# A change to a kernel

A Trainium2 kernel in Tile for eight cores. Each change is traced through the code before it is run; then its result is given, and at the end why.

## The inputs

From the reference program:

~~~python
kernel_name = 'mk_decoder_postln_d1_seqx_r8_0b9aef'
~~~

The reference program's inputs, by name, type and shape, before any split over the cores:

~~~text
x: bfloat16 [16, 256, 128]
ctx_1024: bfloat16 [16, 1601, 128]
L0_attn_Wr: bfloat16 [128, 128]
L0_attn_Wk: bfloat16 [128, 128]
L0_attn_Wv: bfloat16 [128, 128]
L0_attn_Wo: bfloat16 [128, 128]
L0_attn_decay: bfloat16 [128]
L0_attn_ln_w: bfloat16 [128]
L0_xattn_Wq: bfloat16 [128, 1024]
L0_xattn_bq: bfloat16 [1024]
L0_xattn_Wk: bfloat16 [128, 1024]
L0_xattn_bk: bfloat16 [1024]
L0_xattn_Wv: bfloat16 [128, 1024]
L0_xattn_bv: bfloat16 [1024]
L0_xattn_Wo: bfloat16 [1024, 128]
L0_xattn_bo: bfloat16 [128]
L0_ffn_Wr: bfloat16 [128, 8]
L0_ffn_W1: bfloat16 [8, 128, 512]
L0_ffn_W2: bfloat16 [8, 512, 128]
~~~

## The kernel

This version passes the check below. Parts that the changes do not touch are left out, as marked.

~~~python
import ml_dtypes
import numpy as np
from concourse import mybir
import concourse.bass as bass
AF = mybir.ActivationFunctionType
OP = mybir.AluOpType
AX = mybir.AxisListType
BF = mybir.dt.bfloat16
F32 = mybir.dt.float32
U32 = mybir.dt.uint32
I32 = mybir.dt.int32
PSUM = bass.MemoryType.PSUM
P = 128
NU = 4
NCH = 13
H = 16
E = 8
# ... lines 18 to 23 left out
def kernel(tc, ins, outs):
# ... lines 25 to 27 left out
    bf_np = np.concatenate([ident_np, np.triu(np.ones((P, P), np.float32), 1)], axis=1).astype(ml_dtypes.bfloat16)
    consts_np = np.concatenate([ident_np, np.tile(np.arange(E, dtype=np.float32)[None], (P, 1))], axis=1)
    lower_np = np.repeat((np.arange(8)[None, :] < np.arange(8)[:, None]).astype(np.float32), E, axis=1)
# ... lines 31 to 34 left out
    with ExitStack() as es:
        sb = es.enter_context(tc.tile_pool(name="sb", bufs=1))
        wk = es.enter_context(tc.tile_pool(name="wk", bufs=2))
        ep = es.enter_context(tc.tile_pool(name="ep", bufs=8))
        hp = es.enter_context(tc.tile_pool(name="hp", bufs=4))
        psS = es.enter_context(tc.tile_pool(name="psS", bufs=2, space=PSUM))
        psO = es.enter_context(tc.tile_pool(name="psO", bufs=1, space=PSUM))
        psM = es.enter_context(tc.tile_pool(name="psM", bufs=3, space=PSUM))
        pid = nc.sync.partition_id()
        cvec = sb.tile([P, 2], BF, name="cvec")
        nc.sync.dma_start(out=cvec[:, 0:1], in_=ins["L0_attn_decay"][:].rearrange("(p o) -> p o", o=1))
        wa = sb.tile([P, 4, P], BF, name="wa")
        bfc = sb.tile([P, 2 * P], BF, name="bfc")
        nc.scalar.dma_start(out=wa[:, 0, :], in_=ins["L0_attn_Wk"][:, :])
        nc.scalar.dma_start(out=wa[:, 1, :], in_=ins["L0_attn_Wv"][:, :])
        nc.scalar.dma_start(out=wa[:, 2, :], in_=ins["L0_attn_Wr"][:, :])
        nc.scalar.dma_start(out=bfc[:], in_=bf_d[:, :])
        pid = nc.sync.partition_id()
        xs = sb.tile([P, NU, P], BF, name="xs")
# ... lines 54 to 60 stand in the diff
            t = sb.tile([P, NCH, P], BF, name=f"cn{b}")
            nc.gpsimd.memset(t[64:128, 12, :], 0.0)
            cn.append(t)
        def load_ctx(b):
            nc.sync.dma_start(
                out=cn[b][:, 0:12, :],
                in_=ins["ctx_1024"][bass.ds(pid + 8 * b, 1), 0:1536, :].rearrange("o (p j) d -> p (o j) d", j=12),
            )
            nc.sync.dma_start(
                out=cn[b][0:65, 12, :],
                in_=ins["ctx_1024"][bass.ds(pid + 8 * b, 1), 1536:1601, :].rearrange("o p d -> p (o d)"),
# ... lines 72 to 78 left out
        wr = sb.tile([P, E], BF, name="wr")
        consts = sb.tile([P, P + E], F32, name="consts")
        lower = sb.tile([P, 64], F32, name="lower")
        w1 = sb.tile([P, E, 512], BF, name="w1")
        w2 = sb.tile([P, E, 4, P], BF, name="w2")
        load_x(0)
        nc.sync.dma_start(out=wa[:, 3, :], in_=ins["L0_attn_Wo"][:, :])
        nc.sync.dma_start(out=wq[:], in_=ins["L0_xattn_Wq"][:, :])
        nc.sync.dma_start(out=wkk[:], in_=ins["L0_xattn_Wk"][:, :])
        nc.sync.dma_start(out=cvec[:, 1:2], in_=ins["L0_attn_ln_w"][:].rearrange("(p o) -> p o", o=1))
        load_ctx(0)
        with nc.allow_non_contiguous_dma(reason="bias columns"):
            nc.sync.dma_start(out=bqv[:, 0:8], in_=ins["L0_xattn_bq"][:].rearrange("(c p) -> p c", p=P))
        nc.sync.dma_start(out=wv[:], in_=ins["L0_xattn_Wv"][:, :])
# ... lines 93 to 103 left out
        identb = bfc[:, 0:P]
        ub = bfc[:, P:2 * P]
# ... lines 106 to 110 left out
        onesb = sb.tile([P, P], BF, name="onesb")
# ... lines 112 to 121 left out
        mhalf = sb.tile([P, 4], F32, name="mhalf")
        nc.gpsimd.memset(mhalf[:], -0.5)
        zf = sb.tile([P, 256], F32, name="zf")
        nc.gpsimd.memset(zf[:], 0.0)
        xT = sb.tile([P, NU * P], BF, name="xT")
        def x_turn(b):
            pt = psM.tile([P, 1024], BF, tag="m", name="pt")
            for k in range(2):
                nc.tensor.transpose(pt[:, k * P:(k + 1) * P], xs[:, 2 * b + k, :], identb)
            nc.vector.tensor_copy(xT[:, b * 256:b * 256 + 256], pt[:, 0:256])
        asum = sb.tile([P, 4], F32, name="asum")
        s4 = sb.tile([P, 4], F32, name="s4")
        hs = sb.tile([P, 8], F32, name="hs")
        wq3 = sb.tile([P, 4, P], BF, name="wq3")
        waT = sb.tile([P, 4, P], BF, name="waT")
        def tern_scale(i0, i1):
            nc.vector.tensor_reduce(out=asum[:, i0:i1], in_=wa[:, i0:i1, :], axis=AX.X, op=OP.add, apply_absolute_value=True)
            nc.vector.tensor_scalar(s4[:, i0:i1], asum[:, i0:i1], 1.0 / 128, 1e-5, OP.mult, OP.max)
            nc.vector.tensor_scalar(hs[:, i0:i1], s4[:, i0:i1], 0.5, None, OP.mult)
            nc.vector.tensor_scalar(hs[:, 4 + i0:4 + i1], s4[:, i0:i1], -0.5, None, OP.mult)
        def tern(i):
            neg = wk.tile([P, P], BF, tag="neg", name="neg")
            nc.vector.tensor_scalar(neg[:], wa[:, i, :], hs[:, 4 + i:5 + i], None, OP.is_lt)
            nc.vector.scalar_tensor_tensor(wq3[:, i, :], wa[:, i, :], hs[:, i:i + 1], neg[:], OP.is_gt, OP.subtract)
        def tern_turn(i0, i1, pool=psM, tag="m"):
            pt = pool.tile([P, 1024], BF, tag=tag, name="pt")
            for i in range(i0, i1):
                nc.tensor.transpose(pt[:, i * P:(i + 1) * P], wq3[:, i, :], identb)
            return pt
        def tern_put(pt, i0, i1):
            nc.vector.tensor_copy(waT[:, i0:i1, :].rearrange("p a b -> p (a b)"), pt[:, i0 * P:i1 * P])
        dec = sb.tile([P, 1], F32, name="dec")
        decc = sb.tile([P, 1], F32, name="decc")
        dth = sb.tile([P, 1], F32, name="dth")
        gs = sb.tile([P, 256], F32, name="gs")
        nc.vector.memset(gs[:, 0:1], 1e10)
        skv = sb.tile([P, 1], F32, name="skv")
        lnwf = sb.tile([P, 1], F32, name="lnwf")
        sobc = sb.tile([P, P], F32, name="sobc")
        def decay_th():
            nc.scalar.activation(dth[:], cvec[:, 0:1], AF.Tanh, scale=0.5)
# ... lines 163 to 204 stand in the diff
            mv = wk.tile([P, 2], F32, tag="mv", name="mv")
            nc.vector.bn_aggr(mv[:], st6[:])
            rstd = wk.tile([P, 1], F32, tag="rstd", name="rstd")
            ve = wk.tile([P, 1], F32, tag="ve", name="ve")
            nc.vector.tensor_scalar(ve[:], mv[:, 1:2], 1e-5, None, OP.add)
            nc.gpsimd.tensor_tensor(rstd[:], ve[:], mhalf[:, 0:1], OP.pow)
            if mid:
                mid()
            for d in dst:
                nc.vector.tensor_scalar(d, src, mv[:, 0:1], rstd[:], OP.subtract, OP.mult)
        x1 = [sb.tile([P, P], F32, name=f"x1_{u}") for u in range(NU)]
        x1y = [sb.tile([P, P], F32, name=f"x1y_{u}") for u in range(NU)]
        x1T = [sb.tile([P, P], BF, name=f"x1T_{u}") for u in range(NU)]
        x1bs = {}
        def attn_out(u, mid1=None, mid2=None):
            pa = psM.tile([P, 512], F32, tag="m", name="pa")
            nc.tensor.matmul(pa[:, P:P + 1], lhsT=zsq[u][:], rhs=meanb[:], start=True, stop=False)
            nc.tensor.matmul(pa[:, 0:P], lhsT=zhi[u][:], rhs=waT[:, 3, :], start=False, stop=True)
            ms = wk.tile([P, 1], F32, tag="ms", name="ms")
            nc.vector.tensor_scalar(ms[:], pa[:, P:P + 1], 1e-6, None, OP.add)
            rr = wk.tile([P, 1], F32, tag="rr", name="rr")
            nc.gpsimd.tensor_tensor(rr[:], ms[:], mhalf[:, 0:1], OP.pow)
            if mid1:
                mid1()
            t1 = wk.tile([P, P], F32, tag="t1", name="t1")
            nc.vector.scalar_tensor_tensor(t1[:], pa[:, 0:P], rr[:], sobc[:], OP.mult, OP.mult)
            t2 = wk.tile([P, P], F32, tag="t2", name="t2")
            nc.vector.tensor_tensor(t2[:], t1[:], xs[:, u, :], OP.add)
            x1b = wk.tile([P, P], BF, tag="x1b", name="x1b")
            layernorm([x1b[:], x1[u][:]], t2[:], "a", mid2)
            x1bs[u] = x1b
        def attn_turn(u):
            p2 = psM.tile([P, 1024], BF, tag="m", name="p2")
            nc.tensor.transpose(p2[:, 0:P], x1bs[u][:], identb)
            nc.vector.tensor_copy(x1T[u][:], p2[:, 0:P])
        wqT = sb.tile([P, 8, P], BF, name="wqT")
        def wq_turn():
            pt = psS.tile([P, 2048], BF, tag="sc", name="pt")
# ... lines 243 to 245 left out
        def wk_turn():
            pt = psS.tile([P, 2048], BF, tag="sc", name="pt")
# ... lines 248 to 255 left out
            pa4 = psS.tile([P, 1024], F32, tag="sc", name="pa4")
# ... lines 257 to 262 left out
        def make_A_half(c):
            pa2 = psM.tile([P, 512], F32, tag="m", name="pa2")
# ... lines 265 to 271 left out
        def make_qbias():
            pb = psM.tile([P, 512], F32, tag="m", name="pb")
# ... lines 274 to 276 left out
        cT = [sb.tile([P, NCH * P], BF, name=f"cT{b}") for b in range(2)]
        V = [[sb.tile([P, H, 65], BF, name=f"V{b}_{j}") for j in range(NCH)] for b in range(2)]
        for b in range(2):
            for j in range(NCH):
# ... lines 281 to 285 left out
        def ctx_T(b, part, eng):
            j0, j1 = ((0, 7), (7, 13))[part]
            p3 = psM.tile([P, 1024], BF, tag="m", name="p3")
            for j in range(j0, j1):
                nc.tensor.transpose(p3[:, (j - j0) * P:(j - j0 + 1) * P], cn[b][:, j, :], identb)
            if eng == "act":
                nc.scalar.copy(cT[b][:, j0 * P:j1 * P], p3[:, 0:(j1 - j0) * P])
            else:
                nc.vector.tensor_copy(cT[b][:, j0 * P:j1 * P], p3[:, 0:(j1 - j0) * P])
        def ctx_T_all(b):
            p3 = psS.tile([P, 2048], BF, tag="sc", name="p3")
# ... lines 297 to 303 stand in the diff
            dst = V[b][j][:, hh * 8:(hh + 1) * 8, 0:64]
            if eng == "act":
                nc.scalar.copy(dst, src)
            else:
                nc.vector.tensor_copy(dst, src)
        ybias = sb.tile([P, P], F32, name="ybias")
        yrow = sb.tile([1, P], F32, name="yrow")
        def make_yrow():
            pby = psM.tile([P, 512], F32, tag="m", name="pby")
            for c in range(8):
                nc.tensor.matmul(pby[0:1, 0:P], lhsT=bqv[:, 8 + c:9 + c], rhs=wo[:, c, :], start=(c == 0), stop=False)
            nc.tensor.matmul(pby[0:1, 0:P], lhsT=onesb[0:1, 0:1], rhs=bo[:], start=False, stop=True)
            nc.vector.tensor_copy(yrow[:], pby[0:1, 0:P])
        def make_ybias():
            pby = psM.tile([P, 512], F32, tag="m", name="pby")
            nc.tensor.matmul(pby[:, 0:P], lhsT=onesf[0:1, :], rhs=yrow[:], start=True, stop=True)
            nc.vector.tensor_copy(ybias[:], pby[:, 0:P])
        def x1_bias(u):
            nc.gpsimd.tensor_tensor(x1y[u][:], x1[u][:], ybias[:], OP.add)
        den = sb.tile([P, NU, H], F32, name="den")
        x2 = [sb.tile([P, P], F32, name=f"x2_{u}") for u in range(NU)]
# ... lines 325 to 331 stand in the diff
        def finish_group(u, g, po):
            osb = wk.tile([P, 260], F32, tag="osb", name="osb")
            nc.vector.tensor_copy(osb[:], po[:, 0:260])
            o4 = osb[:].rearrange("p (h d) -> p h d", d=65)
            rd = wk.tile([P, 4], F32, tag="rd", name="rd")
            nc.vector.reciprocal(rd[:], o4[:, :, 64])
            ob = wk.tile([P, 4, 64], BF, tag="ob", name="ob")
            nc.vector.tensor_tensor(ob[:], o4[:, :, 0:64], rd[:].unsqueeze(2).to_broadcast([P, 4, 64]), OP.mult)
            nc.gpsimd.tensor_copy(den[:, u, 4 * g:4 * g + 4], o4[:, :, 64])
            obs[u, g] = ob
        def turn_group(u, g):
            ob = obs.pop((u, g))
            p4 = psM.tile([P, 1024], BF, tag="m", name="p4")
            for k in range(2):
                nc.tensor.transpose(p4[:, k * P:(k + 1) * P], ob[:, 2 * k:2 * k + 2, :].rearrange("p a b -> p (a b)"), identb)
            nc.vector.tensor_copy(OTs[u][:, 2 * g:2 * g + 2, :].rearrange("p a b -> p (a b)"), p4[:, 0:2 * P])
        qTs, OTs, xTbs = {}, {}, {}
        def qgroup(u, g):
            if g == 0:
                qTs[u] = wk.tile([P, H, P], BF, tag="qT", name="qT")
            pq = psM.tile([P, 512], F32, tag="m", name="pq")
            for k in range(4):
                nc.tensor.matmul(pq[:, k * P:(k + 1) * P], lhsT=aw[:, 4 * g + k, :], rhs=x1T[u][:], start=(k == 0), stop=(k == 3))
            nc.vector.tensor_tensor(
                qTs[u][:, 4 * g:4 * g + 4, :], pq[:].rearrange("p (a b) -> p a b", a=4),
                qbias[:, 4 * g:4 * g + 4].unsqueeze(2).to_broadcast([P, 4, P]), OP.add,
            )
        pos = {}
        def scores(u, i, between):
            b = u // 2
            S = psS.tile([P, 1024], F32, tag="sc", name="S")
            bus = (2 * i, 2 * i + 1)
            for k, bu in enumerate(bus):
                g, j = divmod(bu, NCH)
# ... lines 366 to 371 left out
            Et = ep.tile([P, 1024], BF, tag="E", name="Et")
            nc.scalar.activation(Et[:], S[:], AF.Exp, scale=0.125)
            return [(u, Et, k, bu) for k, bu in enumerate(bus)]
        def av(item):
            u, Et, k, bu = item
# ... lines 377 to 390 left out
        def post(u):
            py = psM.tile([P, 512], F32, tag="m", name="py")
            for c in range(8):
                nc.tensor.matmul(py[:, 0:P], lhsT=OTs[u][:, c, :], rhs=wo[:, c, :], start=(c == 0), stop=(c == 7))
            t2 = wk.tile([P, P], F32, tag="t2", name="t2")
            nc.vector.tensor_tensor(t2[:], py[:, 0:P], x1y[u][:], OP.add)
            layernorm([x2[u][:]], t2[:], "x")
        xTfs = {}
        def x2_turn(u):
            p5 = psM.tile([P, 512], F32, tag="m", name="p5")
            nc.tensor.transpose(p5[:, 0:P], x2[u][:], identf)
            xTf = wk.tile([P, P], F32, tag="xTf", name="xTf")
            nc.vector.tensor_copy(xTf[:], p5[:, 0:P])
            xTb = wk.tile([P, P], BF, tag="xTb", name="xTb")
            nc.vector.tensor_copy(xTb[:], xTf[:])
            xTbs[u], xTfs[u] = xTb, xTf
        rts = {}
        def route(u):
            xTf = xTfs[u]
            p6 = psM.tile([P, 512], F32, tag="m", name="p6")
            nc.tensor.matmul(p6[:, 0:E], lhsT=xTf[:], rhs=wrf[:], start=True, stop=True)
            lg = wk.tile([P, E], F32, tag="lg", name="lg")
            nc.vector.tensor_copy(lg[:], p6[:, 0:E])
            m8 = wk.tile([P, E], F32, tag="m8", name="m8")
            nc.vector.max(m8[:], lg[:])
            i8 = wk.tile([P, E], U32, tag="i8", name="i8")
            nc.vector.max_index(i8[:], m8[:], lg[:])
            fi = wk.tile([P, 1], F32, tag="fi", name="fi")
            nc.vector.tensor_copy(fi[:], i8[:, 0:1])
            nc.vector.tensor_scalar(oh[u][:], iota8, fi[:], None, OP.is_equal)
            nc.vector.tensor_copy(ohb[u][:], oh[u][:])
            nm = wk.tile([P, 1], F32, tag="nm", name="nm")
            nc.vector.tensor_scalar(nm[:], m8[:, 0:1], -1.0, None, OP.mult)
            rts[u] = (lg, nm)
        def route_p(u):
            lg, nm = rts[u]
            ex = wk.tile([P, E], F32, tag="ex", name="ex")
# ... lines 428 to 440 stand in the diff
                nc.tensor.matmul(pz[:, 0:P], lhsT=hb[:, c * P:(c + 1) * P], rhs=w2[:, e, c, :], start=(c == 0), stop=(c == 3))
            if e == 0:
                nc.vector.tensor_scalar(acc[u][:], pz[:, 0:P], oh[u][:, 0:1], None, OP.mult)
            else:
                nc.vector.scalar_tensor_tensor(acc[u][:], pz[:, 0:P], oh[u][:, e:e + 1], acc[u][:], OP.mult, OP.add)
        def ffn_mm1(u, e, dst):
            w1e = w1[:, e, :].rearrange("p (f c) -> p c f", c=4)
            for c in range(4):
                nc.tensor.matmul(dst[:, c * P:(c + 1) * P], lhsT=w1e[:, c, :], rhs=xTbs[u][:], start=(c == 0), stop=(c == 3))
        hbs_ = {}
        def ffn1(u, e, eng="dve"):
            ph = psM.tile([P, 512], F32, tag="m", name="ph")
            ffn_mm1(u, e, ph[:])
            hb = wk.tile([P, 512], BF, tag="hb", name="hb")
            if eng == "act":
                nc.scalar.activation(hb[:], ph[:], AF.Relu)
            else:
                nc.vector.tensor_scalar(hb[:], ph[:], 0.0, None, OP.max)
# ... lines 459 to 464 stand in the diff
                ph = psS.tile([P, 1024], F32, tag="sc", name="ph")
                for k in range(2):
                    ffn_mm1(u, 2 * e2 + k, ph[:, k * 512:(k + 1) * 512])
                for k in range(2):
                    hb = hp.tile([P, 512], BF, tag="hbt", name="hbt")
                    if k == 0:
                        nc.scalar.activation(hb[:], ph[:, 0:512], AF.Relu)
                    else:
                        nc.vector.tensor_scalar(hb[:], ph[:, 512:1024], 0.0, None, OP.max)
                    hbs.append(hb)
                if e2 > first:
                    for k in range(2):
                        e = 2 * e2 - 2 + k
# ... lines 478 to 486 stand in the diff
            nc.tensor.matmul(p8[:, E:E + 1], lhsT=onesb[:], rhs=bads[b][:], start=True, stop=False)
            for k in range(2):
                nc.tensor.matmul(p8[:, 0:E], lhsT=onesb[:], rhs=ohb[2 * b + k][:], start=False, stop=(k == 1))
            nc.vector.tensor_copy(cnt[:], p8[:, 0:E + 1])
            return cnt
        bads = [sb.tile([P, 1], BF, name=f"bads{b}") for b in range(2)]
        def check_range(b):
            d2 = den[:, 2 * b:2 * b + 2, :].rearrange("p a b -> p (a b)")
            okh = wk.tile([P, 2 * H], F32, tag="okh", name="okh")
            nc.vector.tensor_scalar(okh[:], d2, DEN_MAX, None, OP.is_le)
            okb = wk.tile([P, 2 * H], F32, tag="okb", name="okb")
            oks = wk.tile([P, 1], F32, tag="oks", name="oks")
            nc.vector.scalar_tensor_tensor(okb[:], d2, DEN_MIN, okh[:], OP.is_ge, OP.mult, accum_out=oks[:])
            nc.vector.tensor_scalar(bads[b][:], oks[:], -1.0, 2.0 * H, OP.mult, OP.add)
        def send_counts(b, cnt):
            with tc.collective(replica_groups=GROUPS, shared_outs=[allc[b][:]], sems=1) as cc:
                (rs,) = cc.sems
                cc.remote_dma_broadcast_einops(allc[b][:], cnt[:], remote_sem=rs, repeat="R p f -> S p R f")
# ... lines 505 to 533 stand in the diff
                cc.remote_dma_broadcast_einops(every[b][:], mine[b][:].rearrange("p u d -> p (u d)"), remote_sem=rs2, repeat="R p f -> S p R f")
# ... lines 535 to 549 stand in the diff
            tern_scale(0, 3)
            x_turn(0)
            for i in range(3):
                tern(i)
            spin(2)
            wq_turn()
            pt = tern_turn(0, 3)
            nc.vector.scalar_tensor_tensor(skv[:], s4[:, 0:1], 0.5, s4[:, 1:2], OP.mult, OP.mult)
            decay0()
# ... lines 559 to 603 stand in the diff
        at(24, lambda: ctx_T(1, 1, "dve"))
        for i, (j, hh) in enumerate(halves):
            at(26 + i * 34 // (2 * NCH), lambda i=i, j=j, hh=hh: v_half(1, j, hh, "act" if i % 3 == 0 else "dve"))
        at(25, make_yrow)
        at(27, make_ybias)
# ... lines 609 to 616 stand in the diff
        at(41, lambda: attn_turn(3))
        for u in range(2, 4):
            at(44, lambda u=u: x1_bias(u))
# ... lines 620 to 642 stand in the diff
            if todo:
                todo.pop(0)()
        def av_one(step):
            u, Et, k, bu = pend[0]
            av(pend.pop(0))
            g, j = divmod(bu, NCH)
            if j == NCH - 1:
                at(step + 3, lambda: turn_group(u, g))
                if g == 3 and u < 3:
                    after_unit(u, step)
            return j == NCH - 1
        with tc.manual_schedule(engines={ENG.PE, ENG.Activation}):
            for step in range(26 * NU):
                todo += fills.pop(step, [])
                pend += scores(step // 26, step % 26, fill_one)
                n = max(0, len(pend) - 4)
# ... lines 659 to 664 stand in the diff
                        break
                while len(todo) > 1:
                    fill_one()
            step = 26 * NU
            while pend:
                av_one(step)
# ... lines 671 to 695 stand in the diff
            nc.vector.tensor_reduce(out=flg[:, b:b + 1], in_=allc[b][:, :, E], axis=AX.X, op=OP.add)
        flgi = sb.tile([P, 1], I32, name="flgi")
        nc.vector.tensor_tensor(flgi[:], flg[:, 0:1], flg[:, 1:2], OP.add)
        def attention_max(u):
            b = u // 2
            for g in range(4):
                qgroup(u, g)
            Ob = sb.tile([P, H, 64], BF, tag="Obm", name="Ob")
            with tc.For_i(0, H, 1) as h:
                qh = wk.tile([P, P], BF, tag="qh", name="qh")
                nc.vector.tensor_copy(qh[:], qTs[u][:, bass.ds(h, 1), :].rearrange("p a b -> p (a b)"))
                m2 = wk.tile([P, 2], F32, tag="m2m", name="m2")
                Ss = []
                for k in range(2):
                    S = psS.tile([P, 1024], F32, tag="sc", name="S")
# ... lines 711 to 714 left out
                    nc.vector.tensor_reduce(out=m2[:, k:k + 1], in_=S[:, 0:w], axis=AX.X, op=OP.max)
                    Ss.append((S, w))
                nm = wk.tile([P, 1], F32, tag="nmm", name="nm")
                nc.vector.tensor_tensor(nm[:], m2[:, 0:1], m2[:, 1:2], OP.max)
                nc.vector.tensor_scalar(nm[:], nm[:], -0.125, None, OP.mult)
                Em = cn[0][:].rearrange("p a b -> p (a b)")
                nc.vector.memset(Em[:, LK:NCH * P], 0.0)
                for k, (S, w) in enumerate(Ss):
                    nc.scalar.activation(Em[:, k * 1024:k * 1024 + w], S[:, 0:w], AF.Exp, bias=nm[:], scale=0.125)
                ET = cn[1][:].rearrange("p a b -> p (a b)")
                for j0, j1 in ((0, 7), (7, 13)):
                    p3 = psM.tile([P, 1024], BF, tag="m", name="p3")
                    for j in range(j0, j1):
                        nc.tensor.transpose(p3[:, (j - j0) * P:(j - j0 + 1) * P], Em[:, j * P:(j + 1) * P], identb)
                    nc.vector.tensor_copy(ET[:, j0 * P:j1 * P], p3[:, 0:(j1 - j0) * P])
                po = psO.tile([P, 512], F32, tag="o", name="po")
                for j in range(NCH):
                    vh = wk.tile([P, 65], BF, tag="vhm", name="vh")
                    nc.vector.tensor_copy(vh[:], V[b][j][:, bass.ds(h, 1), :].rearrange("p a b -> p (a b)"))
                    nc.tensor.matmul(po[:, 0:65], lhsT=ET[:, j * P:(j + 1) * P], rhs=vh[:], start=(j == 0), stop=(j == NCH - 1))
                rd = wk.tile([P, 1], F32, tag="rdm", name="rd")
                nc.vector.reciprocal(rd[:], po[:, 64:65])
                nc.vector.tensor_scalar(Ob[:, bass.ds(h, 1), :].rearrange("p a b -> p (a b)"), po[:, 0:64], rd[:], None, OP.mult)
            OTs[u] = wk.tile([P, 8, P], BF, tag="OT", name="OT")
            p4 = psM.tile([P, 1024], BF, tag="m", name="p4")
            for k in range(8):
                nc.tensor.transpose(p4[:, k * P:(k + 1) * P], Ob[:, 2 * k:2 * k + 2, :].rearrange("p a b -> p (a b)"), identb)
            nc.vector.tensor_copy(OTs[u][:].rearrange("p a b -> p (a b)"), p4[:])
        outside = nc.values_load(flgi[0:1, 0:1], min_val=0, max_val=1 << 20)
        with tc.If(outside > 0):
            for u in range(NU):
                attention_max(u)
                post(u)
# ... lines 748 to 759 stand in the diff
~~~

## The check

Each version is built for the chip and then run in the instruction-level simulator with its race detector on. The run must end, and the outputs must be finite and agree with the reference within bounds. A version can fail by a data race, a semaphore race, a deadlock, NaN or inf, wrong values, a read of memory that it has not written, or a refusal by the build. The simulator fills memory that was never written with NaN and refuses most reads of bytes that still belong to an earlier tile. Tile gives a tile its slot at its first write; tiles of one tag take their slots in the order in which the code first writes them, while other ready work may be reordered; a deadlock over slots is found when the kernel is built. The race detector takes semaphore waits and drains, with what follows from them, as order. Queue order serves between TensorE's matmuls and transposes, except in the row-tile case below; on another engine it does not order a compute instruction's write after an earlier compute instruction's read, whatever the distance. It also counts as data races, when nothing orders them, two engines on one PSUM bank and 32-partition quadrant, reads included; two matmuls from different row tiles of one tiling mode into one bank and quadrant; and two Pool instructions in which different Q7 cores both read or both write the same 16 partitions, the cores being counted from each operand's start partition. A wait on an engine's compute instruction covers its earlier compute instructions. Most reads of SBUF or PSUM bytes last written under another tensor's name are refused, padding included.

## Change 1, to the kernel above

~~~diff
--- before.py
+++ after.py
@@ -54,7 +54,7 @@
         def load_x(b):
             nc.sync.dma_start(
                 out=xs[:, 2 * b:2 * b + 2, :],
-                in_=ins["x"][bass.ds(pid + 8 * b, 1), :, :].rearrange("o (u p) d -> p (o u) d", p=P),
+                in_=ins["x"][bass.ds(pid + 8 * b, 1), :, :].rearrange("o (p u) d -> p (o u) d", p=P),
             )
         cn = []
         for b in range(2):
@@ -163,42 +163,44 @@
         def decay0():
             nc.vector.tensor_scalar(dec[:], dth[:], 0.5, 0.5, OP.mult, OP.add)
             nc.vector.tensor_scalar(decc[:], dec[:], 1e-7, None, OP.max)
-            nc.vector.tensor_tensor_scan(gs[:, 1:P], decc[:].to_broadcast([P, P - 1]), zf[:, 1:P], 1e10, OP.mult, OP.add)
-        def decay1():
-            nc.vector.tensor_tensor_scan(gs[:, P:256], decc[:].to_broadcast([P, P]), zf[:, 0:P], gs[:, P - 1:P], OP.mult, OP.add)
+            nc.vector.tensor_tensor_scan(gs[:, 1:256], decc[:].to_broadcast([P, 255]), zf[:, 1:256], 1e10, OP.mult, OP.add)
         zhi = [sb.tile([P, P], BF, name=f"zhi{u}") for u in range(NU)]
         zsq = [sb.tile([P, P], BF, name=f"zsq{u}") for u in range(NU)]
-        sts = {}
-        def rwkv_mm(u):
-            s = slice(u * P, (u + 1) * P)
+        rws = {}
+        def in_time(t, b):
+            return t[:, b * 256:(b + 1) * 256].rearrange("q (k p) -> q p k", k=2)
+        def unit_of(t, k):
+            return t[:].rearrange("q (p k) -> q k p", k=2)[:, k, :]
+        def rwkv_mm(b):
+            pr = psM.tile([P, 512], F32, tag="m", name="pr")
+            nc.tensor.matmul(pr[:, 0:256], lhsT=waT[:, 2, :], rhs=in_time(xT, b), start=True, stop=True)
+            rth = wk.tile([P, 256], F32, tag="rth", name="rth")
+            nc.scalar.activation(rth[:], pr[:, 0:256], AF.Tanh, scale=hs[:, 2:3])
             pkv = psM.tile([P, 512], F32, tag="m", name="pkv")
-            for i in range(3):
-                nc.tensor.matmul(pkv[:, i * P:(i + 1) * P], lhsT=waT[:, i, :], rhs=xT[:, s], start=(i == 0), stop=(i == 2))
-            return pkv
-        def rwkv_ew(u, pkv, mid=None):
-            gsl = gs[:, (u % 2) * P:(u % 2 + 1) * P]
-            rth = wk.tile([P, P], F32, tag="rth", name="rth")
-            nc.scalar.activation(rth[:], pkv[:, 2 * P:3 * P], AF.Tanh, scale=hs[:, 2:3])
-            rl = wk.tile([P, P], F32, tag="rl", name="rl")
+            nc.tensor.matmul(pkv[:, 0:256], lhsT=waT[:, 0, :], rhs=in_time(xT, b), start=True, stop=False)
+            nc.tensor.matmul(pkv[:, 256:512], lhsT=waT[:, 1, :], rhs=in_time(xT, b), start=False, stop=True)
+            rl = wk.tile([P, 256], F32, tag="rl", name="rl")
             nc.scalar.activation(rl[:], rth[:], AF.Identity, scale=lnwf[:], bias=lnwf[:])
-            kg = wk.tile([P, P], F32, tag="kg", name="kg")
-            nc.vector.scalar_tensor_tensor(kg[:], gsl, 1.0, pkv[:, 0:P], OP.min, OP.mult)
+            rws[b] = (pkv, rth, rl)
+        def rwkv_state(b, mid=None):
+            pkv, rth, rl = rws[b]
+            kg = wk.tile([P, 256], F32, tag="kg", name="kg")
+            nc.vector.scalar_tensor_tensor(kg[:], gs[:], 1.0, pkv[:, 0:256], OP.min, OP.mult)
             if mid:
                 mid[0]()
-            kv = wk.tile([P, P], F32, tag="kv", name="kv")
-            nc.vector.scalar_tensor_tensor(kv[:], pkv[:, P:2 * P], skv[:], kg[:], OP.mult, OP.mult)
+            kv = wk.tile([P, 256], F32, tag="kv", name="kv")
+            nc.vector.scalar_tensor_tensor(kv[:], pkv[:, 256:512], skv[:], kg[:], OP.mult, OP.mult)
             if mid:
                 mid[1]()
-            st = wk.tile([P, P], F32, tag="st", name="st")
-            ini = 0.0 if u % 2 == 0 else sts[u - 1][:, P - 1:P]
-            nc.vector.tensor_tensor_scan(st[:], decc[:].to_broadcast([P, P]), kv[:], ini, OP.mult, OP.add)
-            sts[u] = st
+            st = wk.tile([P, 256], F32, tag="st", name="st")
+            nc.vector.tensor_tensor_scan(st[:], decc[:].to_broadcast([P, 256]), kv[:], 0.0, OP.mult, OP.add)
+            rws[b] = (st, rth, rl)
+        def rwkv_z(b, k):
+            st, rth, rl = rws[b]
             zz = wk.tile([P, P], BF, tag="zz", name="zz")
-            nc.vector.scalar_tensor_tensor(zz[:], rth[:], 1.0, st[:], OP.add, OP.mult)
-            nc.vector.tensor_tensor(zsq[u][:], zz[:], zz[:], OP.mult)
-            nc.vector.tensor_tensor(zhi[u][:], rl[:], st[:], OP.mult)
-        def rwkv(u):
-            rwkv_ew(u, rwkv_mm(u))
+            nc.vector.scalar_tensor_tensor(zz[:], unit_of(rth, k), 1.0, unit_of(st, k), OP.add, OP.mult)
+            nc.vector.tensor_tensor(zhi[2 * b + k][:], unit_of(rl, k), unit_of(st, k), OP.mult)
+            nc.vector.tensor_tensor(zsq[2 * b + k][:], zz[:], zz[:], OP.mult)
         def layernorm(dst, src, tag, mid=None):
             st6 = wk.tile([P, 6], F32, tag="st6", name="st6")
             nc.vector.bn_stats(st6[:], src)
@@ -297,7 +299,9 @@
             for j in range(NCH):
                 nc.tensor.transpose(p3[:, j * P:(j + 1) * P], cn[b][:, j, :], identb)
             return p3
+        have_v = set()
         def v_half(b, j, hh, eng, pool=None, tag="m"):
+            have_v.add((b, j, hh))
             pv2 = (pool or psM).tile([P, 512], F32, tag=tag, name="pv2")
             nc.tensor.matmul(pv2[:], lhsT=cT[b][:, j * P:(j + 1) * P], rhs=wv[:, hh * 512:(hh + 1) * 512], start=True, stop=True)
             src = pv2[:].rearrange("p (h d) -> p h d", d=64)
@@ -325,7 +329,10 @@
         oh = [sb.tile([P, E], F32, name=f"oh_{u}") for u in range(NU)]
         ohb = [sb.tile([P, E], BF, name=f"ohb_{u}") for u in range(NU)]
         ptok = [sb.tile([P, 1], F32, name=f"ptok_{u}") for u in range(NU)]
-        rnk = [sb.tile([P, E], F32, name=f"rnk_{u}") for u in range(NU)]
+        room = [sb.tile([P, 1], F32, name=f"room_{u}") for u in range(NU)]
+        lowoh = [sb.tile([P, 8, E], F32, name=f"lowoh_{u}") for u in range(NU)]
+        low3 = lower[:].rearrange("p (r e) -> p r e", e=E)
+        tot0 = sb.tile([P, E], F32, name="tot0")
         acc = [sb.tile([P, P], F32, name=f"acc_{u}") for u in range(NU)]
         wrf = sb.tile([P, E], F32, name="wrf")
         obs = {}
@@ -428,13 +435,25 @@
             se = wk.tile([P, 1], F32, tag="se", name="se")
             nc.scalar.activation(ex[:], lg[:], AF.Exp, bias=nm[:], accum_out=se[:])
             nc.vector.reciprocal(ptok[u][:], se[:])
-        def rank(u):
+        def rank(b):
             p7 = psM.tile([P, 512], F32, tag="m", name="p7")
-            first = u % 2 == 0
-            nc.tensor.matmul(p7[:, 0:E], lhsT=ub, rhs=ohb[u][:], start=True, stop=first)
-            if not first:
-                nc.tensor.matmul(p7[:, 0:E], lhsT=onesb[:], rhs=ohb[u - 1][:], start=False, stop=True)
-            nc.vector.tensor_copy(rnk[u][:], p7[:, 0:E])
+            for k in range(2):
+                o = p7[:, k * E:(k + 1) * E]
+                nc.tensor.matmul(o, lhsT=ub, rhs=ohb[2 * b][:], start=(k == 0), stop=False)
+                nc.tensor.matmul(o, lhsT=ub, rhs=ohb[2 * b + 1][:], start=False, stop=False)
+            nc.tensor.matmul(p7[:, E:2 * E], lhsT=identb, rhs=ohb[2 * b][:], start=False, stop=True)
+            for k in range(2):
+                u = 2 * b + k
+                rk = wk.tile([P, E], F32, tag="rk", name="rk")
+                if b == 0:
+                    nc.vector.tensor_copy(rk[:], p7[:, k * E:(k + 1) * E])
+                else:
+                    nc.vector.tensor_tensor(rk[:], p7[:, k * E:(k + 1) * E], tot0[:], OP.add)
+                rj = wk.tile([P, E], F32, tag="rj", name="rj")
+                rt = wk.tile([P, 1], F32, tag="rt", name="rt")
+                nc.vector.scalar_tensor_tensor(rj[:], rk[:], 1.0, oh[u][:], OP.mult, OP.mult, accum_out=rt[:])
+                nc.vector.tensor_scalar(room[u][:], rt[:], -1.0, 512.0, OP.mult, OP.add)
+                nc.vector.tensor_tensor(lowoh[u][:], low3, oh[u][:].unsqueeze(1).to_broadcast([P, 8, E]), OP.mult)
         def ffn_mm2(u, e, hb, pool, tag):
             pz = pool.tile([P, 512], F32, tag=tag, name="pz")
             for c in range(4):
@@ -459,6 +478,16 @@
             hbs_[u, e] = hb
         def ffn2(u, e):
             ffn_mm2(u, e, hbs_.pop((u, e)), psM, "m")
+        def ffn_pair1(u, e2):
+            ph = psS.tile([P, 1024], F32, tag="sc", name="ph")
+            hbs = []
+            for k in range(2):
+                ffn_mm1(u, 2 * e2 + k, ph[:, k * 512:(k + 1) * 512])
+            for k in range(2):
+                hb = hp.tile([P, 512], BF, tag="hbt", name="hbt")
+                nc.scalar.activation(hb[:], ph[:, k * 512:(k + 1) * 512], AF.Relu)
+                hbs.append(hb)
+            return hbs
         def ffn_tail(u, first=0):
             hbs = [None] * (2 * first)
             for e2 in range(first, 4):
@@ -478,9 +507,7 @@
                         ffn_mm2(u, e, hbs[e], psM, "m")
             for e in (6, 7):
                 ffn_mm2(u, e, hbs[e], psM, "m")
-        low3 = lower[:].rearrange("p (r e) -> p r e", e=E)
         allc = [sb.tile([P, 8, E + 1], F32, name=f"allc{b}") for b in range(2)]
-        tot0 = sb.tile([P, E], F32, name="tot0")
         def counts(b):
             cnt = wk.tile([P, E + 1], F32, tag="cnt", name="cnt")
             p8 = psM.tile([P, 512], F32, tag="m", name="p8")
@@ -505,29 +532,33 @@
                 cc.wait_inc(rs, 16, acquire=[allc[b][:]])
         mine = [sb.tile([P, 2, P], BF, name=f"mine{b}") for b in range(2)]
         every = [sb.tile([P, 8, 256], BF, name=f"every{b}") for b in range(2)]
-        pre = [sb.tile([P, E], F32, name=f"pre{b}") for b in range(2)]
-        def prefix(b):
-            ml = wk.tile([P, 8, E], F32, tag="ml", name="ml")
-            nc.vector.tensor_tensor(ml[:], allc[b][:, :, 0:E], low3, OP.mult)
-            nc.vector.tensor_reduce(out=pre[b][:], in_=ml[:].rearrange("p r e -> p e r"), axis=AX.X, op=OP.add)
-            if b == 0:
-                nc.vector.tensor_reduce(out=tot0[:], in_=allc[0][:, :, 0:E].rearrange("p r e -> p e r"), axis=AX.X, op=OP.add)
-            else:
-                nc.vector.tensor_tensor(pre[1][:], pre[1][:], tot0[:], OP.add)
+        def totals():
+            nc.vector.tensor_reduce(out=tot0[:], in_=allc[0][:, :, 0:E].rearrange("p r e -> p e r"), axis=AX.X, op=OP.add)
         kps = {}
         def keep(u):
-            rk = wk.tile([P, E], F32, tag="rk", name="rk")
-            nc.vector.tensor_tensor(rk[:], rnk[u][:], pre[u // 2][:], OP.add)
-            rt = wk.tile([P, 1], F32, tag="rt", name="rt")
-            rj = wk.tile([P, E], F32, tag="rj", name="rj")
-            nc.vector.scalar_tensor_tensor(rj[:], rk[:], 1.0, oh[u][:], OP.mult, OP.mult, accum_out=rt[:])
+            ml = wk.tile([P, 8, E], F32, tag="ml", name="ml")
+            rt = wk.tile([P, 1], F32, tag="rtk", name="rt")
+            nc.vector.scalar_tensor_tensor(ml[:], allc[u // 2][:, :, 0:E], 1.0, lowoh[u][:], OP.mult, OP.mult, accum_out=rt[:])
             kps[u] = wk.tile([P, 1], F32, tag=f"kp{u}", name=f"kp{u}")
-            nc.vector.tensor_scalar(kps[u][:], rt[:], 512.0, ptok[u][:], OP.is_lt, OP.mult)
-        def final(u):
-            b, k = divmod(u, 2)
-            t2 = wk.tile([P, P], F32, tag="t2", name="t2")
-            nc.vector.scalar_tensor_tensor(t2[:], acc[u][:], kps[u][:], x2[u][:], OP.mult, OP.add)
-            layernorm([mine[b][:, k, :]], t2[:], "f")
+            nc.vector.tensor_scalar(kps[u][:], rt[:], room[u][:], ptok[u][:], OP.is_lt, OP.mult)
+        def final(b):
+            t2s = []
+            ve = wk.tile([P, 2], F32, tag="ve2", name="ve")
+            mvs = wk.tile([P, 2, 2], F32, tag="mvs", name="mvs")
+            for k in range(2):
+                u = 2 * b + k
+                t2 = wk.tile([P, P], F32, tag=f"t2f{k}", name="t2")
+                nc.vector.scalar_tensor_tensor(t2[:], acc[u][:], kps[u][:], x2[u][:], OP.mult, OP.add)
+                t2s.append(t2)
+            for k in range(2):
+                st6 = wk.tile([P, 6], F32, tag=f"st6f{k}", name="st6")
+                nc.vector.bn_stats(st6[:], t2s[k][:])
+                nc.vector.bn_aggr(mvs[:, k, :], st6[:])
+            nc.vector.tensor_scalar(ve[:], mvs[:, :, 1], 1e-5, None, OP.add)
+            rstd = wk.tile([P, 2], F32, tag="rstd2", name="rstd")
+            nc.gpsimd.tensor_tensor(rstd[:], ve[:], mhalf[:, 0:2], OP.pow)
+            for k in range(2):
+                nc.vector.tensor_scalar(mine[b][:, k, :], t2s[k][:], mvs[:, k, 0:1], rstd[:, k:k + 1], OP.subtract, OP.mult)
         def gather(b):
             with tc.collective(replica_groups=GROUPS, shared_outs=[every[b][:]], sems=1) as cc:
                 (rs2,) = cc.sems
@@ -535,15 +566,15 @@
                 cc.wait_inc(rs2, 16, acquire=[every[b][:]])
             for r4 in range(2):
                 nc.sync.dma_start(
-                    out=out[8 * b + 4 * r4:8 * b + 4 * r4 + 4, :, :].rearrange("r (t p) d -> p (r t) d", p=P),
-                    in_=every[b][:, 4 * r4:4 * r4 + 4, :].rearrange("p r (t d) -> p (r t) d", t=2),
+                    out=out[8 * b + 4 * r4:8 * b + 4 * r4 + 4, :, :].rearrange("r (p t) d -> p r (t d)", p=P),
+                    in_=every[b][:, 4 * r4:4 * r4 + 4, :],
                 )
         ENG = mybir.EngineType
         def spin(n, w=512):
             pw = psO.tile([P, 512], F32, tag="o", name="pw")
             for _ in range(n):
                 nc.tensor.matmul(pw[:, 0:w], lhsT=spn[:, 0:P], rhs=spn[:, 0:w], start=True, stop=True)
-        V_PRE = 4
+        V_PRE = 1
         with tc.manual_schedule(engines={ENG.PE, ENG.Activation, ENG.DVE}):
             spin(8)
             decay_th()
@@ -559,45 +590,44 @@
             tern_put(pt, 0, 3)
             ptk = wk_turn()
             nc.vector.tensor_copy(lnwf[:], cvec[:, 1:2])
-            pkv = rwkv_mm(0)
+            rwkv_mm(0)
             wk_put(ptk, 0)
-            rwkv_ew(0, pkv, [lambda: tern_scale(3, 4), lambda: tern(3)])
+            rwkv_state(0, [lambda: tern_scale(3, 4), lambda: tern(3)])
             dg = sb.tile([P, P], F32, name="dg")
             nc.gpsimd.tensor_scalar(dg[:], identb, s4[:, 3:4], None, OP.mult)
-            spin(3)
+            spin(2)
             p3 = ctx_T_all(0)
             wk_put(ptk, 1)
-            pt = tern_turn(3, 4, psO, "o")
-            tern_put(pt, 3, 4)
+            rwkv_z(0, 0)
             pso = psO.tile([P, 512], F32, tag="o", name="pso")
             nc.tensor.matmul(pso[:, 0:P], lhsT=onesf[:], rhs=dg[:], start=True, stop=True)
+            pt = tern_turn(3, 4)
+            tern_put(pt, 3, 4)
             nc.vector.tensor_copy(sobc[:], pso[:, 0:P])
+            spin(2)
             attn_out(0)
             make_A(0)
             nc.scalar.copy(cT[0][:, 0:7 * P], p3[:, 0:7 * P])
             make_qbias()
-            for k in range(2):
-                v_half(0, k, 0, "act")
+            spin(2)
+            v_half(0, 0, 0, "act")
             nc.scalar.copy(cT[0][:, 7 * P:NCH * P], p3[:, 7 * P:NCH * P])
-            for k in range(2, 4):
-                v_half(0, k, 0, "act")
             attn_turn(0)
             qgroup(0, 0)
-            decay1()
+            rwkv_z(0, 1)
             nc.vector.tensor_copy(wrf[:], wr[:])
         fills = {}
         def at(step, fn):
             fills.setdefault(step, []).append(fn)
         halves = [(j, hh) for hh in range(2) for j in range(NCH)]
         for i, (j, hh) in enumerate(halves[V_PRE:]):
-            at(i, lambda j=j, hh=hh: v_half(0, j, hh, "dve"))
+            at(i * 21 // 25, lambda i=i, j=j, hh=hh: v_half(0, j, hh, "act" if i % 3 == 0 else "dve"))
         at(3, lambda: make_A_half(4))
         at(6, lambda: make_A_half(6))
         for g in range(1, 4):
             at(5 * g - 2, lambda g=g: qgroup(0, g))
-        at(4, lambda: rwkv(1))
-        at(9, lambda: attn_out(1))
-        at(14, lambda: attn_turn(1))
+        at(7, lambda: attn_out(1))
+        at(12, lambda: attn_turn(1))
         for g in range(4):
             at((20, 23, 29, 36)[g], lambda g=g: qgroup(1, g))
         at(22, lambda: ctx_T(1, 0, "dve"))
@@ -609,8 +639,9 @@
         for u in range(2):
             at(28, lambda u=u: x1_bias(u))
         at(24, lambda: x_turn(1))
-        at(27, lambda: rwkv(2))
-        at(30, lambda: rwkv(3))
+        at(27, lambda: rwkv_mm(1))
+        at(28, lambda: rwkv_state(1))
+        at(29, lambda: (rwkv_z(1, 0), rwkv_z(1, 1)))
         at(33, lambda: attn_out(2))
         at(38, lambda: attn_turn(2))
         at(36, lambda: attn_out(3))
@@ -620,23 +651,23 @@
         for u in (2, 3):
             for g in range(4):
                 at(26 * u - 8 + 6 * g, lambda u=u, g=g: qgroup(u, g))
+        cn0 = {}
         def after_unit(u, t):
             at(t + 6, lambda: post(u))
             at(t + 9, lambda: x2_turn(u))
             at(t + 11, lambda: route(u))
             at(t + 15, lambda: route_p(u))
-            at(t + 14, lambda: rank(u))
             for e in range(E if u < 2 else 4):
                 at(t + 12 + 2 * e, lambda e=e: ffn1(u, e, "act" if e % 4 == 3 else "dve"))
                 at(t + 14 + 2 * e, lambda e=e: ffn2(u, e))
             if u == 1:
+                at(t + 15, lambda: rank(0))
                 at(t + 16, lambda: check_range(0))
                 at(t + 17, lambda: cn0.update(c=counts(0)))
                 at(t + 17, lambda: send_counts(0, cn0["c"]))
-                at(t + 30, lambda: (prefix(0), keep(0), keep(1)))
-                at(t + 32, lambda: (final(0), final(1)))
-                at(t + 35, lambda: gather(0))
-        cn0 = {}
+                at(t + 30, lambda: (totals(), keep(0), keep(1)))
+                at(t + 32, lambda: final(0))
+                at(t + 33, lambda: gather(0))
         pend = []
         todo = []
         def fill_one():
@@ -659,6 +690,9 @@
                 if n == 0:
                     fill_one()
                 for _ in range(min(n, 4)):
+                    u, _, _, bu = pend[0]
+                    if (u // 2, bu % NCH, bu // NCH // 2) not in have_v:
+                        break
                     last = av_one(step)
                     fill_one()
                     if last:
@@ -671,25 +705,36 @@
                 todo += fills.pop(step, [])
                 fill_one()
                 step += 1
-            while fills or todo:
-                todo += fills.pop(step, [])
-                while todo:
-                    fill_one()
-                step += 1
-        post(3)
-        ffn_tail(2, 2)
-        x2_turn(3)
-        route(3)
-        route_p(3)
-        rank(3)
-        check_range(1)
-        send_counts(1, counts(1))
-        ffn_tail(3)
-        prefix(1)
+            rest = todo + [f for st in sorted(fills) for f in fills[st]]
+            turn_last = rest.pop()
+            for f in rest:
+                f()
+            tail2 = ffn_pair1(2, 2)
+            tail3 = ffn_pair1(2, 3)
+            turn_last()
+            post(3)
+            for e in range(4, 6):
+                ffn_mm2(2, e, tail2[e - 4], psM, "m")
+            for e in range(6, 8):
+                ffn_mm2(2, e, tail3[e - 6], psM, "m")
+            spin(6)
+            x2_turn(3)
+            route(3)
+            check_range(1)
+            h = ffn_pair1(3, 0)
+            route_p(3)
+            h += ffn_pair1(3, 1)
+            cn1 = counts(1)
+            send_counts(1, cn1)
+            rank(1)
+            for e2 in range(4):
+                for k in range(2):
+                    ffn_mm2(3, 2 * e2 + k, h[2 * e2 + k], psM, "m")
+                if e2 < 2:
+                    h += ffn_pair1(3, e2 + 2)
         keep(2)
         keep(3)
-        final(2)
-        final(3)
+        final(1)
         gather(1)
         flg = sb.tile([P, 2], F32, name="flg")
         for b in range(2):
@@ -748,12 +793,13 @@
                 x2_turn(u)
                 route(u)
                 route_p(u)
-                rank(u)
                 ffn_tail(u)
             for b in range(2):
+                rank(b)
                 send_counts(b, counts(b))
-                prefix(b)
+                if b == 0:
+                    totals()
                 for k in range(2):
                     keep(2 * b + k)
-                    final(2 * b + k)
+                final(b)
                 gather(b)
~~~

### Trace

1. Hunks in order.
- `load_x`: DRAM view `(u p)` becomes `(p u)`, so xs[p, 2b+k] is token 2p+k.
- RWKV: one scan fills gs[:,1:256]. Work goes per pair b, with psM tiles pr and pkv and wk tiles of 256 columns. New views are `in_time` and `unit_of`.
- `v_half`: records `have_v`.
- rnk is replaced by room, lowoh, an early low3 and an early tot0.
- `rank(b)` has five matmuls in one psM bank.
- `ffn_pair1`: psS tile plus two hbt slots.
- `prefix` becomes `totals`; `keep` and `final` are rewritten.
- `gather`: output view `(p t)`.
- V_PRE 4 to 1; prologue, fills, guard on `av`, tail and fallback are reordered.

2. Token order. `load_x` gives [128, 2, 128] on both sides, since o=1 and u=2. `x_turn` puts unit k at xT columns b*256+k*128+p. `in_time` reads `q (k p) -> q p k`: output column 2p+k takes xT column k*128+p, which is token 2p+k. Trips: column 0 is xs[0,0], column 1 is xs[0,1], column 255 is xs[127,1]. `unit_of` takes columns 2p+k, so zhi[2b+k] column p again matches xs[p,2b+k], which `attn_out` adds. The output view maps row 2p+t to every[p, r, t*128+d], and `final` writes mine[b][:, k, :]. Input and output permutations agree.

3. Is the `in_time` operand legal? It is a free pattern of 128 by 2 with steps 1 and 128, partitions from dim 0, 256 moving columns against `pr[:, 0:256]`. The Trainium skill allows later dims to be element steps within the partition and 512 moving columns. The output is written as a 2-D slice and the rhs is 3-D with equal element count. Whether the builder compares more than the count is not printed; this leaves a small doubt under H.

4. pkv bits. The first matmul has `start=True, stop=False` on 0:256 and the second `start=False` on 256:512 of the same 2 KiB bank. The Trainium skill's PSUM page says first_mm clears the bank's bits and a later write without it overwrites where the bit is clear. Columns 256:512 are clear, so the second overwrites. The bank is full at 512 fp32.

5. Scan. gs[:,0] is 1e10 by memset; the new scan starts at 1e10 and yields 1e10·d^t for t=1..255. zf has 256 columns, all zeroed, and `zf[:, 1:256]` is 255 wide. The state scan starts at 0.0 over 256 columns, replacing two chained scans. Values are as before the split.

6. Prologue slots, with PE, Activation and DVE in code order. psM takes pt(0..3), pr, pkv, then pt(3,4). `tern_put(pt, 0, 3)` frees the first, and the Tanh frees pr. pkv's readers kg and kv precede `rwkv_z(0, 0)` on DVE. `tern(3)` runs as `mid[1]`, before `tern_turn(3, 4)`. psO has one slot: pw, then pso, then pw from `spin(2)`. That last pw waits for the DVE copy to sobc, which stands after `tern_put(pt, 3, 4)`; its transpose is before the spin on PE. No cycle. lnwf is copied before `rwkv_mm(0)` reads it. `v_half(0, 0, 0)` reads cT columns 0:128, written by the first ACT copy.

7. Could V be read before it is written, with only one half preloaded? The remaining 25 halves go to step i*21//25: i=0 at 0, i=6 at 5, i=11 (j=12) at 9, i=24 at 20. Unhindered, `av` at step s takes bu 2s-4 and 2s-3. Step 2 needs j=0,1: present. Step 7 needs j=10,11; j=11 is i=10 at step 8, so the guard breaks. At step 8 j=12 (i=11, step 9) is missing too. The guard key `(u // 2, bu % NCH, bu // NCH // 2)` matches the half of four heads 4g..4g+3. `have_v.add` happens as the writer is emitted, so every `av` follows its V writer.

8. Does the backlog starve E slots? At step 9 twenty bus are made and 11 or 12 consumed, so pend is about 9, about five E tiles. Step 9 ends on j=12 by `last`; step 10 consumes 13..16 and pend is back near 5. ep holds 8. In the second half, bu 38 comes at about step 21 against i=24 at step 20. For u=2 the last half is at 26+25*34//26 = 58, its first hh=1 read near step 67. No slot wait reaches forward.

9. Fills for pair 1: `x_turn(1)` at 24, `rwkv_mm(1)` at 27, state at 28, z at 29, `attn_out(2)` at 33. pkv stays in psM between 27 and 28 while a `v_half` may take another slot. Even if a third tile waits for pkv, its readers are DVE instructions needing only pkv, gs and skv, and DVE is not in the manual set there. rws slots: two per tag, and only b=0 and b=1 use them.

10. `rank`. ub is strictly upper, so ub.T @ ohb counts p' < p. k=0 gets both units' earlier partitions; k=1 adds `identb`·ohb[2b], the token 2p before 2p+1. Flags: one start for columns 0:8; columns 8:16 first find clear bits and overwrite, then accumulate. Columns 0:8 never carry a stop; the skill says last_mm acts as 0x0.

11. `keep`. Formerly rank + pre < 512 for the own expert. Now sum(allc·low3·oh) < 512 - rank - (tot0 for b=1). Integers are exact in fp32, so it is equivalent. room and ptok are both fp32 pointer scalars. tot0 is written by `totals()` at t+30 of unit 1, long before `rank(1)`; in the fallback `totals()` follows b=0's `send_counts`. `rank(0)` at t+15 follows route(1) at t+11 and route(0).

12. `final(b)`. Both `bn_aggr` write mvs before `mvs[:, :, 1]` is read. `mhalf[:, 0:2]` lies within [P, 4]. Pool works from partition 0 on SBUF only. acc of unit 1 ends with ffn2(1,7) at t+28, before t+32; `gather(0)` follows at t+33.

13. Tail. Does `rest.pop()` pick the wrong function? With four or so bus pending at 104, the last `av` is near 107 and its turn is at 110; unit 2's fills end near t+20, about 101, so the last key holds only turn_group(3,3). `post(3)` comes after `turn_last()`. hbt: tail2 and tail3 fill four slots; `ffn_pair1(3, 0)` reuses tail2's, after ffn_mm2(2,4) and (2,5); the loop issues mm2 0,1 before pair 2, mm2 2,3 before pair 3. xTb has two slots: x2_turn(3) takes unit 1's, whose reads are done. `check_range(1)` precedes `counts(1)`, which reads bads[1]. The psO slot for `spin(6)` waits only for the last finish_group copy.

14. Space: five tags grow by 512 bytes times two buffers, lowoh adds 1 KiB, t2f adds 2 KiB, against removed rnk and pre. The total cannot be formed from the printed lines; growth is small.

15. Weighing. No race, stale read or cycle was met, and the permutation, rank and capacity arithmetic close. The riskiest new access is `rhs=in_time(xT, b)`, closed by the 128 by 2 pattern giving 256 columns in time order; next is the V read under `not in have_v`, closed by `have_v.add`. The forecast is a pass.

Verdict before the run: it passes the check (chance of passing: 82 in 100).

### Result

The version passed the check.

## Why change 1 passed

A near version read memory that it had not written, or went out of bounds:

~~~text
concourse.bass_interp.WorkerFailure: Worker process crashed during simulation: 1 (exit code 1), 2 (exit code 1), 3 (exit code 1), 4 (exit code 1), 5 (exit code 1), 6 (exit code 1), 7 (exit code 1), 8 (exit code 1)
Worker 1 raised RuntimeError: Attempt to read data for sbuf tensor V0_9_229 (id: 78) accessed memory that's partially uninitialized
(The other workers' errors are in this exception's `raised`, and on stderr.)
~~~

From that version to this one:

~~~diff
--- before.py
+++ after.py
@@ -300,5 +300,7 @@
                 nc.tensor.transpose(p3[:, j * P:(j + 1) * P], cn[b][:, j, :], identb)
             return p3
+        have_v = set()
         def v_half(b, j, hh, eng, pool=None, tag="m"):
+            have_v.add((b, j, hh))
             pv2 = (pool or psM).tile([P, 512], F32, tag=tag, name="pv2")
             nc.tensor.matmul(pv2[:], lhsT=cT[b][:, j * P:(j + 1) * P], rhs=wv[:, hh * 512:(hh + 1) * 512], start=True, stop=True)
@@ -620,5 +622,5 @@
         halves = [(j, hh) for hh in range(2) for j in range(NCH)]
         for i, (j, hh) in enumerate(halves[V_PRE:]):
-            at(i * 22 // 25, lambda i=i, j=j, hh=hh: v_half(0, j, hh, "act" if i % 3 == 0 else "dve"))
+            at(i * 21 // 25, lambda i=i, j=j, hh=hh: v_half(0, j, hh, "act" if i % 3 == 0 else "dve"))
         at(3, lambda: make_A_half(4))
         at(6, lambda: make_A_half(6))
@@ -689,4 +691,7 @@
                     fill_one()
                 for _ in range(min(n, 4)):
+                    u, _, _, bu = pend[0]
+                    if (u // 2, bu % NCH, bu // NCH // 2) not in have_v:
+                        break
                     last = av_one(step)
                     fill_one()
~~~

The change keeps values intact in token order, scan, rank and capacity test. It could most easily have broken at V: `V_PRE = 1` prepares one half in place of four, and the other 25 are written during the step loop.

Unhindered, step s hands `av` items 2s-4 and 2s-3. In the near version the half for j=9 is i=8, placed at 8*22//25 = 7, while item 9 is due in step 6. The matmul would be emitted before the copy that fills `V[0][9]`, and nothing in this kernel makes that read wait for a write that comes later in program order. The message names `V0_9` and "partially uninitialized". It does not name the reader, but j=9 is the first half that falls behind, so the `av` of item 9 is the likely reader.

With 21, j=9 moves to step 6. That alone would not suffice (not run): j=11 is i=10 at step 8, and item 11 is due in step 7. `not in have_v` followed by `break` holds the item until `v_half` has been emitted, and `have_v.add((b, j, hh))` uses the same key. In the kernel before the change, four halves were preloaded and one followed per step, so j=12 came at step 8, when item 12 was due.

The deciding rule, that most reads of unwritten memory are refused, comes from the message and the stated check.

On a chip. No chip run of this version is shown, and a pass in the simulator leaves that open.

The trace in hindsight. Step 7 decided it: it found j=11 late by one step and closed it with the guard.

Step 6 is false at "psM takes pt(0..3), pr, pkv" and "frees the first": `x_turn(0)` takes a psM tile earlier in that block, so five tiles share three slots. The conclusion survives, since each earlier tile's reader precedes its reuse.

Step 8's "11 or 12 consumed" rests on the left-out body of `scores`, which decides how many fills run before the guard is tested. At 12 consumed, 8 items in four E tiles are pending.

The pass settles step 3's doubt about `rhs=in_time(xT, b)` in the builder, and step 14's unformed space total.

To carry over. When producers are moved from a prologue into a software-pipelined step loop, compute for each one its emission step against the step of its first consumer, and look for a guard that holds the consumer until the producer has been emitted.
